# A change to a kernel

A Trainium2 kernel in raw Bass. Each change is traced through the code before it is run; then its result is given, and at the end why.

## The inputs

From the reference program:

~~~python
kernel_name = 'mk_conv_seq_d2_conv_nchw256_r2_6fe9de'
~~~

The reference program's inputs, by name, type and shape:

~~~text
x: float32 [8, 128, 32, 32]
L0_conv_norm_w: float32 [128]
L0_conv_norm_b: float32 [128]
L0_conv_wq: float32 [128, 128]
L0_conv_bq: float32 [128]
L0_conv_wk: float32 [128, 128]
L0_conv_bk: float32 [128]
L0_conv_wv: float32 [128, 128]
L0_conv_bv: float32 [128]
L0_conv_wp: float32 [128, 128]
L0_conv_bp: float32 [128]
L1_conv_w1: float32 [49, 32]
L1_conv_b1: float32 [32]
L1_conv_w2: float32 [32, 3]
L1_conv_b2: float32 [3]
L1_conv_wr: float32 [128, 128]
~~~

## The kernel

This version passes the check below. Parts that the changes do not touch are left out, as marked.

~~~python
from contextlib import ExitStack
import numpy as np
import concourse.bass as bass
from concourse import mybir
F32 = mybir.dt.float32
F32R = mybir.dt.float32r
ALU = mybir.AluOpType
ACT = mybir.ActivationFunctionType
AX = mybir.AxisListType
B, C, SIDE = 8, 128, 32
N = SIDE * SIDE
P = 128
HALF = 512
TILES = N // P
GROUPS = 16
GN_EPS = 1e-6
SCALE = float(C) ** -0.5
# ... lines 18 to 65 left out
def halves(t):
# ... lines 67 to 69 left out
    hi = short(t)
    return hi, short(t - hi)
def thirds(t, hi, lo):
    t[0:NF], t[K_MID:K_MID + NF], t[K_LO:K_LO + NF] = hi, lo, hi
def shape_tables():
# ... lines 75 to 83 left out
    for a in range(-r, r + 1):
# ... lines 85 to 88 left out
        o.append(z.T @ (dft.conj().T @ wrapped @ dft) @ z)
# ... lines 90 to 111 left out
    for c in range(2):
        for hl in range(16):
            for a in range(NZ):
                for q in range(NZ):
                    v = z[16 * c + hl, a]
                    syn[hl * NZ + q, T_PR + c * P + a * NZ + q] = v
                    for half in (0, LO):
                        syn[half + a * NZ + q, T_EX + c * CH + hl * NZ + q] = -v
# ... lines 120 to 132 left out
    for i, (a, b) in enumerate(taps):
# ... lines 134 to 146 left out
def attention_filter_kernel(nc, x, norm_w, norm_b, wq, bq, wk, bk, wv, bv, wp, bp, w1, b1, w2, b2,
                            wr, xt, anh, anl, syh, syl, gam, misc, out):
    x_v = x.rearrange("b c h w -> b c (h w)")
    out_v = out.rearrange("b c h w -> c b (h w)")
    with ExitStack() as ctx:
        def sb(name, shape, dt=F32):
            return ctx.enter_context(nc.sbuf_tensor(name, shape, dt))
        def sem(name):
            return ctx.enter_context(nc.semaphore(name))
        X = sb("X", [P, B * N])
        T = sb("T", [P, N])
        XTF = sb("XTF", [P, N])
        HNH, HNL = sb("HNH", [P, N], F32R), sb("HNL", [P, N], F32R)
        QK = sb("QK", [P, 4 * N], F32R)
        QH, QL, KH, KL = (QK[:, i * N:(i + 1) * N] for i in range(4))
        VH, VL = sb("VH", [P, TILES, P], F32R), sb("VL", [P, TILES, P], F32R)
        E = sb("E", [P, 4 * N])
        ETH = sb("ETH", [P, 2 * TILES * HALF], F32R)
        ETL = sb("ETL", [P, 2 * TILES * HALF], F32R)
        XTH, XTL = sb("XTH", [P, TILES, P], F32R), sb("XTL", [P, TILES, P], F32R)
        R = sb("R", [P, B * UR])
        ANH, ANL = sb("ANH", [P, UW], F32R), sb("ANL", [P, UW], F32R)
        MISC = sb("MISC", [P, M_END])
        WRAW = E[:, 0:5 * P].rearrange("p (i c) -> p i c", i=5)
        WT = E[:, 5 * P:9 * P].rearrange("p (i c) -> p i c", i=4)
        WPT = E[:, 9 * P:10 * P]
        WH, WL = sb("WH", [P, 4, P], F32R), sb("WL", [P, 4, P], F32R)
        VEC = sb("VEC", [P, 6])
# ... lines 175 to 180 stand in the diff
        GA, GB = sb("GA", [P, 1]), sb("GB", [P, 1])
        GAO = sb("GAO", [P, 1])
        MINUS_HALF, ONE = sb("MINUS_HALF", [P, 1]), sb("ONE", [P, 1])
        HALF_POWER = sb("HALF_POWER", [P, 1])
        UNUSED = sb("UNUSED", [P, 1])
        NMX, RS, RI = sb("NMX", [P, 2]), sb("RS", [P, 4]), sb("RI", [P, 4])
        W1, B1, W2 = sb("W1", [NK, HID]), sb("B1", [HID, 1]), sb("W2", [HID, 3])
        B2 = sb("B2", [NK, 3])
        C25, W1S, HIDV = sb("C25", [NF, B]), sb("W1S", [NF, HID]), sb("HIDV", [HID, B])
        ML = sb("ML", [NK, ML_END, B])
# ... lines 191 to 193 left out
        def images(k):
            return slice(BATCHES[k][0], BATCHES[k][0] + BATCHES[k][1])
        K = sb("K", [NK, B])
        K3 = sb("K3", [K_ROWS, 2 * B], F32R)
        PS = ctx.enter_context(nc.psum_tensor("PS", [P, 8 * HALF], F32))
        eye = MISC[:, M_EYE:M_EYE + P]
        avg = MISC[:, M_AVG:M_AVG + P]
        QI, KI, VI, RI_ = 0, 1, 2, 3
        def s_bank(t):
            return PS[:, (t % 2) * N:(t % 2 + 1) * N]
        def bank(i, n=HALF, parts=P):
            return PS[0:parts, i * HALF:i * HALF + n]
        ET_BANK, PV_BANK, MISC_BANK = 4, 6, 7
# ... lines 207 to 212 stand in the diff
        def carve(n):
            a = at[0]
            at[0] += n
            return ETH[:, a:a + n], ETL[:, a:a + n]
        SYH, SYL = carve(T_END)
        SYL = SYL[:, 0:T_COS]
        RTH, RTL = carve(4 * P)
        V3 = carve(P)[0]
        KB = carve(P)[0]
# ... lines 222 to 227 stand in the diff
        R3S = XTF[0:NK, 4 * P:5 * P]
        G3S = XTF[0:NK, 7 * P:8 * P]
        GC = XTF[0:CH, 5 * P:5 * P + B * 4 * NZ]
# ... lines 231 to 237 stand in the diff
            p_s v_mx a_exp v_ri g_scl p_tr a_hi v_lo
            p_pv v_x1 g_x1 p_xt a_xh v_xl p_u a_ur
            g_m2 g_mag p_c25 v_c25 p_hid v_hid p_par v_par v_ml v_n2 g_nr a_lam v_ex a_ex p_sum v_k
            p_k3 a_k3 v_k3 g_g3z p_g v_g
# ... lines 242 to 245 left out
        def passes(hi1, lo1, hi2, lo2):
            return ((hi1, hi2), (hi1, lo2), (lo1, hi2))
# ... lines 248 to 257 left out
        def is_later(n):
            return not isinstance(n, int) or n > 0
        @block.sync
        def _(sp):
# ... lines 262 to 264 left out
            sp.wait_ge(s["d_vec"], 16 * 6)
# ... lines 266 to 271 left out
            for b in range(1, B):
                sp.dma_start(X[:, b * N:(b + 1) * N], x_v[b]).then_inc(s["d_xs"], 16)
# ... lines 274 to 277 left out
            with sp.Fori(0, B - 1) as b:
                sp.wait_ge(s["v_o"], 2 * b + 2)
                sp.dma_start(out_v[:, bass.ds(b, 1), :], X[:, bass.ds(b * N, N)])\
                    .then_inc(s["d_out"], 16)
            for h in range(2):
                half = slice(h * HALF, (h + 1) * HALF)
                sp.wait_ge(s["v_o"], 2 * (B - 1) + h + 1)
                sp.dma_start(out_v[:, B - 1, half], X[:, (B - 1) * N + h * HALF:][:, 0:HALF])\
# ... lines 286 to 288 left out
        def _(pe):
            def mm(o, a, b_, start, stop):
                return pe.matmul(o, a, b_, start=start, stop=stop)
            pe.wait_ge(s["d_misc"], 16)
            def group_norm_mean(n, bk_):
                pe.wait_ge(s["v_st"], 3 * n + 3)
                mm(bank(bk_)[:, GN1_AT:GN1_AT + 1], avg, MV[:, 0:1], True, True)\
                    .then_inc(s["p_gn1"], 1)
            def group_norm_variance(n, bk_):
                pe.wait_ge(s["v_gn"], 6 * n + 2)
                mm(bank(bk_)[:, GN2_AT:GN2_AT + 1], avg, GD[:], True, True).then_inc(s["p_gn2"], 1)
            group_norm_mean(0, PV_BANK)
            pe.wait_ge(s["d_w"], 16 * 3)
            pe.wait_ge(s["d_w2"], 16 * 2)
            for slot, i in enumerate((0, 1, 3, 4)):
                ins = pe.transpose(bank(MISC_BANK)[:, slot * P:(slot + 1) * P], WRAW[:, i, :], eye)
            ins.then_inc(s["p_wt"], 1)
            group_norm_variance(0, PV_BANK)
            pe.wait_ge(s["v_wpt"], 1)
            pe.wait_ge(s["v_gn"], 3)
            pe.wait_ge(s["d_vec"], 16 * 6)
            mm(bank(PV_BANK)[:, 0:P], WRAW[:, 2, :], WPT, True, True)
# ... lines 311 to 323 stand in the diff
                                                      HNH[:, h * HALF:(h + 1) * HALF],
# ... lines 325 to 337 stand in the diff
                                 r[:, h * HALF:(h + 1) * HALF], n == 0, n == 2)
                ins.then_inc(s["p_s"], 1)
            def transposes(b, t):
                pe.wait_ge(s["g_scl"], TILES * b + t + 1)
                for k in range(2):
                    if is_later(b) or t > 0:
                        pe.wait_ge(s["v_lo"], 2 * (TILES * b + t) + k - 1)
                    for j in range(4):
                        c0 = (t % 4) * N + (4 * k + j) * P
                        ins = pe.transpose(bank(ET_BANK + k)[:, j * P:(j + 1) * P],
                                           E[:, c0:c0 + P], eye)
                    ins.then_inc(s["p_tr"], 1)
            def values(b, h, c, pv=PV_BANK):
                if c == 0:
                    pe.wait_ge(s["v_lo"], 16 * b + 8 * h + 8)
                    if pv == PV_BANK and (is_later(b) or h > 0):
# ... lines 354 to 358 left out
                for j in (2 * c, 2 * c + 1):
                    e0 = (h * TILES + j) * HALF
                    for n, (a, r) in enumerate(passes(VH[:, j, :], VL[:, j, :],
                                                      ETH[:, e0:e0 + HALF], ETL[:, e0:e0 + HALF])):
                        ins = mm(bank(pv), a, r, j == 0 and n == 0, j == TILES - 1 and n == 2)
# ... lines 364 to 367 left out
            def out_project(p, h, nxt):
                pe.wait_ge(s["v_ol"], 2 * p + h + 1)
                if h == 0:
                    if is_later(p):
                        pe.wait_ge(s["a_ur"], p)
                else:
                    pe.wait_ge(s["v_xl"], 2 * p + 1)
                    if nxt:
                        pe.wait_ge(s["v_gn"], 6 * p + 15)
                d_ = slice(h * HALF, (h + 1) * HALF)
                for n, (a, r) in enumerate(passes(WH[:, VI, :], WL[:, VI, :],
                                                  HNH[:, d_], HNL[:, d_])):
                    ins = mm(bank(MISC_BANK), a, r, n == 0, n == 2)
                ins.then_inc(s["p_op"], 1)
            def x1_transposes(p, h):
                pe.wait_ge(s["v_x1"], 2 * p + h + 1)
                for j in range(4):
                    c0 = h * HALF + j * P
                    ins = pe.transpose(bank(MISC_BANK)[:, j * P:(j + 1) * P], T[:, c0:c0 + P], eye)
                ins.then_inc(s["p_xt"], 1)
            def features(t, o):
                start, width, at = ana_cols(t)
                cols = slice(start, start + width)
                for n, (a, r) in enumerate(passes(XTH[:, t, :], XTL[:, t, :],
# ... lines 392 to 401 left out
            def rt(n):
                pe.wait_ge(s["g_rst"], 2 * n + 2)
                if is_later(n):
# ... lines 405 to 407 left out
                for i, c in enumerate((1, 2, 3, 0)):
# ... lines 409 to 411 left out
            def r3(n, after_mix=True):
# ... lines 413 to 417 left out
                for c in range(2):
                    w = slice(T_PR + c * P, T_PR + (c + 1) * P)
                    d_ = slice((2 + c) * P, (3 + c) * P)
                    for a, r in passes(SYH[0:CH, w], SYL[0:CH, w], RTH[0:CH, d_], RTL[0:CH, d_]):
                        ins = mm(bank(5)[:, 0:P], a, r, m == 0, m == 5)
                        m += 1
                ins.then_inc(s["p_r3"], 1)
            def v3(n):
                pe.wait_ge(s["a_r3"], n + 1)
                pe.wait_ge(s["a_g3s"], n + 1)
                mm(bank(5)[:, P:2 * P], G3S, R3S, True, True).then_inc(s["p_v3"], 1)
            def vt(n):
                pe.wait_ge(s["v_gl"], n + 1)
                for i in range(4):
                    d_ = slice(i * P, (i + 1) * P)
                    g = slice(i * CH, (i + 1) * CH)
                    jobs = list(passes(GH[0:CH, g], GL[0:CH, g], RTH[0:CH, d_], RTL[0:CH, d_]))
                    if i >= 2:
                        if i == 2:
                            pe.wait_ge(s["v_v3l"], n + 1)
                        w = slice(T_EX + (i - 2) * CH, T_EX + (i - 1) * CH)
                        jobs += [(SYH[:, w], V3), (SYL[0:NK, w], V3[0:NK, :])]
                    for m, (a, r) in enumerate(jobs):
                        ins = mm(bank(6)[0:CH, d_], a, r, m == 0, m == len(jobs) - 1)
                ins.then_inc(s["p_vt"], 1)
            def khat(n, h):
# ... lines 444 to 446 left out
                if is_later(n):
                    pe.wait_ge(s["a_kh2"], 2 * n + h - 1)
                w = slice(T_COS + h * HALF, T_COS + (h + 1) * HALF)
                mm(bank(2 + h), KB[0:K_ROWS, :], SYH[0:K_ROWS, w], True, True)\
                    .then_inc(s["p_kh"], 1)
            def z(b, h):
# ... lines 453 to 456 left out
                d_ = slice((2 + h) * P, (3 + h) * P)
                for a, r in passes(VTH[0:CH, d_], VTL[0:CH, d_], SYH[0:CH, T_U2:T_U2 + HALF],
                                   SYL[0:CH, T_U2:T_U2 + HALF]):
                    jobs.append((bank(h), a, r))
                w = slice(T_U1 + h * 256, T_U1 + (h + 1) * 256)
                grid = bank(h).rearrange("c (h w) -> c h w", w=SIDE)
                for i in range(2):
                    d_ = slice(i * P, (i + 1) * P)
                    for a, r in passes(VTH[0:CH, d_], VTL[0:CH, d_], SYH[0:CH, w], SYL[0:CH, w]):
                        jobs.append((grid[:, :, 16 * i:16 * (i + 1)], a,
                                     r.rearrange("c (h w) -> c h w", w=16)))
                for m, (o, a, r) in enumerate(jobs):
                    ins = mm(o, a, r, m == 0, m == len(jobs) - 1)
                ins.then_inc(s["p_z"], 1)
            def mix(b, h, last=False):
# ... lines 472 to 475 left out
                if is_later(b):
                    pe.wait_ge(s["v_o"], 2 * b + h - 1)
                d_ = slice(h * HALF, (h + 1) * HALF)
                for m, (a, r) in enumerate(passes(WH[:, RI_, :], WL[:, RI_, :],
                                                  ZH[:, d_], ZL[:, d_])):
                    ins = mm(bank(MIX_BANK[h]), a, r, m == 0, m == 2)
                ins.then_inc(s["p_o"], 1)
# ... lines 483 to 491 stand in the diff
                    if cur:
                        if t >= 2:
                            pe.wait_ge(s["a_exp"], TILES * b + t - 1)
# ... lines 495 to 509 left out
                            values(p, 1, 1)
                            x1_transposes(p, 0)
                        if t == 4:
                            values(p, 1, 2)
# ... lines 514 to 519 stand in the diff
                    if t == 4:
                        if prev:
                            pe.wait_ge(s["v_xl"], 2 * p + 1)
                        if cur:
# ... lines 524 to 526 left out
                        elif cur:
# ... lines 528 to 532 left out
                    if t == 6:
# ... lines 534 to 537 left out
                        if cur:
                            if not prev:
                                pe.wait_ge(s["v_w1s"], 1)
                            values(b, 0, 0)
                    if t == 7:
                        if prev:
                            x1_transposes(p, 1)
                        if cur:
# ... lines 546 to 551 stand in the diff
                    project(b + 1, KI, "p_k", N)
                if prev:
                    analysis(p)
            def centre(k):
                pe.wait_ge(s["g_mag"], k + 1)
                o = bank(BATCHES[k][2])
                for i, b in enumerate(range(B)[images(k)]):
                    ins = mm(o[0:NF, i:i + 1], R[:, b * UR + UO + 2 * CH + NF:b * UR + UO + UA],
                             MISC[:, M_MEAN:M_MEAN + 1], True, True)
                ins.then_inc(s["p_c25"], 1)
            def hidden(k):
                _, n, at_, _, _ = BATCHES[k]
                pe.wait_ge(s["v_c25"], k + 1)
                mm(bank(at_)[0:HID, HID_AT:HID_AT + n], W1S[:], C25[:, images(k)], True, True)\
                    .then_inc(s["p_hid"], 1)
            def parameters(k):
                _, n, at_, _, _ = BATCHES[k]
                pe.wait_ge(s["v_hid"], k + 1)
                for j in range(3):
                    ins = mm(bank(at_)[0:NK, PAR_AT + j * n:PAR_AT + (j + 1) * n],
# ... lines 572 to 574 left out
            def kernel_sum(k):
                _, n, _, at_, _ = BATCHES[k]
                pe.wait_ge(s["a_ex"], k + 1)
                mm(bank(at_)[0:NK, SUM_AT:SUM_AT + n], MISC[0:NK, M_ONES:M_ONES + NK],
                   ML[:, ML_K, images(k)], True, True).then_inc(s["p_sum"], 1)
            def kernel_thirds(k):
                _, n, _, at_, _ = BATCHES[k]
                pe.wait_ge(s["v_k"], k + 1)
                for g, w in enumerate((M_SEL, M_SELT)):
                    ins = mm(bank(at_)[0:K_ROWS, K3_AT + g * n:K3_AT + (g + 1) * n],
                             MISC[0:NK, w:w + K_ROWS], K[:, images(k)], True, True)
                ins.then_inc(s["p_k3"], 1)
            def borders(k, part):
# ... lines 588 to 593 left out
                for i in range(BORDER_PARTS[part], BORDER_PARTS[part + 1]):
                    if i < 2 * NZ:
                        ins = mm(bank(at_)[0:CH, g_at + i * 2 * n:g_at + (i + 1) * 2 * n],
                                 GAMR[:, i * CH:(i + 1) * CH], k3, True, True)
                    else:
                        c = i - 2 * NZ
                        ins = mm(bank(at_)[0:NK, G3_AT + c * n:G3_AT + (c + 1) * n],
# ... lines 601 to 638 left out
            def step(i, more):
# ... lines 640 to 643 left out
                if more:
                    r3(i + 1, after_mix=is_later(i))
# ... lines 646 to 675 left out
                    pe.wait_ge(s["v_k3"], 2)
                if i == 3:
                    pe.wait_ge(s["v_g"], 6)
                mix(i, 1, last=more == 0)
# ... lines 680 to 686 stand in the diff
                act.dma_start(VEC[:, i:i + 1], v.rearrange("(c a) -> c a", a=1))\
                    .then_inc(s["d_vec"], 16)
# ... lines 689 to 698 stand in the diff
            def value_hi(b, k, prev):
                act.wait_ge(s["d_xt"], 16 * b + 16)
                if prev and k == 0:
                    act.wait_ge(s["p_vf"], b)
                if prev and k == 1:
                    act.wait_ge(s["p_pv"], 2 * b)
                act.activation(VH[:, 4 * k:4 * k + 4, :], xt_half(k), ACT.Copy)\
                    .then_inc(s["a_vh"], 1)
            def out_hi(p, h, pv=PV_BANK):
                act.wait_ge(s["p_pv"], 2 * p + h + 1)
# ... lines 709 to 723 stand in the diff
                               bias=NMX[:, t % 2:t % 2 + 1],
                               accum_out=RS[:, t % 4:t % 4 + 1]).then_inc(s["a_exp"], 1)
            def et_hi(b, t):
                h, i = t // 4, t % 4
                et = ETH[:, :].rearrange("p (h j n) -> p h j n", h=2, j=TILES)
                for k in range(2):
                    act.wait_ge(s["p_tr"], 2 * (TILES * b + t) + k + 1)
                    act.activation(et[:, h, 4 * k:4 * k + 4, i * P:(i + 1) * P],
                                   bank(ET_BANK + k).rearrange("p (j n) -> p j n", j=4),
                                   ACT.Copy).then_inc(s["a_hi"], 1)
            def misc_hi(dst, done, n, out_sem):
                act.wait_ge(s[done], n)
                act.activation(dst, bank(MISC_BANK).rearrange("p (j n) -> p j n", j=4), ACT.Copy)\
                    .then_inc(s[out_sem], 1)
            def k_hi(n):
# ... lines 739 to 743 left out
                act.activation(KB[0:K_ROWS, :], K3[:, col:col + 1].bitcast(F32)
                               .broadcast_to([K_ROWS, P]), ACT.Copy).then_inc(s["a_kbh"], 1)
            def g_hi(n):
                act.wait_ge(s["v_gf"], n + 1)
                if is_later(n):
                    act.wait_ge(s["p_vt"], n)
                act.activation(GH[0:CH, :], GF[0:CH, :], ACT.Copy).then_inc(s["a_gh"], 1)
            def khat_copy(n, h):
                act.wait_ge(s["p_kh"], 2 * n + h + 1)
                if is_later(n):
                    act.wait_ge(s["g_kx"], 2 * n + h - 1)
                act.activation(KHAT[:, h * HALF:(h + 1) * HALF], bank(2 + h), ACT.Copy)\
                    .then_inc(s["a_kh2"], 1)
            def copy(dst, src, done, n, out_sem):
                act.wait_ge(s[done], n)
                act.activation(dst, src, ACT.Copy).then_inc(s[out_sem], 1)
            def z_hi(b, h):
                d_ = slice(h * HALF, (h + 1) * HALF)
                copy(ZH[:, d_], ZF[:, d_], "v_z", 2 * b + h + 1, "a_zh")
# ... lines 763 to 766 left out
            def g3_copy(n):
# ... lines 768 to 771 left out
                act.activation(G3S.rearrange("p (s c) -> p s c", s=2)[:, :, 0:NK],
                               G3C[:, n * NK:(n + 1) * NK].rearrange("p (s c) -> p s c", s=1)
                               .broadcast_to([NK, 2, NK]), ACT.Copy).then_inc(s["a_g3s"], 1)
            def v3_hi(n):
                copy(V3, bank(5)[:, P:2 * P], "p_v3", n + 1, "a_v3h")
            def vt_hi(n):
                copy(VTH[0:CH, :], bank(6, HALF, CH), "p_vt", n + 1, "a_vth")
# ... lines 779 to 787 stand in the diff
                    if cur and t >= 2:
                        et_hi(b, t - 2)
                    if prev and t == 1:
                        et_hi(p, 7)
# ... lines 792 to 807 left out
                if nxt:
                    project_hi(QH, 0, BQS[:, 0:1], "p_q", "a_qh", b + 1)
                    project_hi(KH, N, VEC[:, 3:4], "p_k", "a_kh", b + 1)
# ... lines 811 to 814 left out
            def features_copy(p, at_):
                act.wait_ge(s["p_u"], p + 1)
                act.activation(R[:, bass.ds(p * UR, UR)], bank(at_, UR), ACT.Copy)\
# ... lines 818 to 822 left out
            def kernel_exp(k):
                act.wait_ge(s["v_ex"], k + 1)
                act.activation(ML[:, ML_K, images(k)], ML[:, ML_E, images(k)], ACT.Exp,
                               scale=-1.0).then_inc(s["a_ex"], 1)
            def thirds_hi(k):
                b0, n, _, at_, _ = BATCHES[k]
                act.wait_ge(s["p_k3"], k + 1)
                act.activation(K3[:, 2 * b0:2 * (b0 + n)],
                               bank(at_)[0:K_ROWS, K3_AT:K3_AT + 2 * n], ACT.Copy)\
# ... lines 832 to 883 left out
        def _(dve):
            TT, TS, STT = dve.tensor_tensor, dve.tensor_scalar, dve.scalar_tensor_tensor
            def stats(n):
                for h in range(2):
                    dve.bn_stats(STAT[:, 6 * h:6 * h + 6], X[:, bass.ds(n * N + h * HALF, HALF)])\
                        .then_inc(s["v_st"], 1)
                dve.wait_ge(s["v_st"], 3 * n + 2)
            def stats_end():
                dve.bn_aggr(MV[:], STAT[:]).then_inc(s["v_st"], 1)
            def group_norm_a(n, bk_):
                dve.wait_ge(s["p_gn1"], n + 1)
                TT(GM[:], bank(bk_)[:, GN1_AT:GN1_AT + 1], MV[:, 0:1], ALU.subtract)\
                    .then_inc(s["v_gn"], 1)
                dve.wait_ge(s["v_gn"], 6 * n + 1)
                TS(GD[:], GM[:], GM[:, 0:1], MV[:, 1:2], ALU.mult, ALU.add)\
                    .then_inc(s["v_gn"], 1)
            def group_norm_b(n, bk_):
                dve.wait_ge(s["p_gn2"], n + 1)
                TS(GS[:], bank(bk_)[:, GN2_AT:GN2_AT + 1], GN_EPS, None, ALU.add)\
                    .then_inc(s["v_gn"], 1)
            def group_norm_c(n):
                if is_later(n):
                    dve.wait_ge(s["v_gao"], n)
                    dve.wait_ge(s["p_bv"], n)
                dve.wait_ge(s["g_gn"], n + 1)
                TS(GA[:], GD[:], VEC[:, 0:1], None, ALU.mult).then_inc(s["v_gn"], 1)
                dve.wait_ge(s["v_gn"], 6 * n + 4)
                TS(GS[:], GM[:], MV[:, 0:1], GA[:, 0:1], ALU.add, ALU.mult)\
                    .then_inc(s["v_gn"], 1)
                dve.wait_ge(s["v_gn"], 6 * n + 5)
                TS(GB[:], GS[:], -1.0, VEC[:, 1:2], ALU.mult, ALU.add).then_inc(s["v_gn"], 1)
                dve.wait_ge(s["v_gn"], 6 * n + 6)
            def bias_of(n):
# ... lines 917 to 955 stand in the diff
                    dve.wait_ge(s[done], 2 * b + h + 1)
# ... lines 957 to 962 stand in the diff
                    .then_inc(s["v_mx"], 1)
            def row_sum(b, t):
                dve.wait_ge(s["a_exp"], TILES * b + t + 1)
                dve.reciprocal(RI[:, t % 4:t % 4 + 1], RS[:, t % 4:t % 4 + 1])\
                    .then_inc(s["v_ri"], 1)
            def et_lo(b, t):
                h, i = t // 4, t % 4
                etl, eth = (e[:, :].rearrange("p (h j n) -> p h j n", h=2, j=TILES)
                            for e in (ETL, ETH))
                for k in range(2):
                    dve.wait_ge(s["a_hi"], 2 * (TILES * b + t) + k + 1)
                    part = (slice(None), h, slice(4 * k, 4 * k + 4), slice(i * P, (i + 1) * P))
                    TT(etl[part], bank(ET_BANK + k).rearrange("p (j n) -> p j n", j=4),
                       eth[part].bitcast(F32), ALU.subtract).then_inc(s["v_lo"], 1)
            def misc_lo(lo, hi, done, n, out_sem):
                dve.wait_ge(s[done], n)
                TT(lo, bank(MISC_BANK).rearrange("p (j n) -> p j n", j=4), hi.bitcast(F32),
                   ALU.subtract).then_inc(s[out_sem], 1)
            def out_lo(p, h, pv=PV_BANK):
                d_ = slice(h * HALF, (h + 1) * HALF)
                dve.wait_ge(s["a_oh"], 2 * p + h + 1)
                STT(out=HNL[:, d_], in0=bank(pv), scalar=GAO[:, 0:1],
                    in1=HNH[:, d_].bitcast(F32), op0=ALU.mult, op1=ALU.subtract)\
                    .then_inc(s["v_ol"], 1)
            def residual(p, h):
# ... lines 988 to 990 left out
                STT(out=T[:, h * HALF:(h + 1) * HALF], in0=bank(MISC_BANK),
                    scalar=BV[:, bass.ds(p, 1)], in1=X[:, bass.ds(p * N + h * HALF, HALF)],
                    op0=ALU.add, op1=ALU.add).then_inc(s["v_x1"], 1)
            def lo(dst, full, hi, done, n, out_sem):
                dve.wait_ge(s[done], n)
                TT(dst, full, hi.bitcast(F32), ALU.subtract).then_inc(s[out_sem], 1)
            def g_full(n):
                if is_later(n):
                    dve.wait_ge(s["v_gl"], n)
                gc = GC[:, bass.ds(n * 4 * NZ, 4 * NZ)]
                TT(GF[0:CH, :].rearrange("p (c w q) -> p c w q", c=4, w=16),
                   gc.rearrange("p (c a q) -> p c a q", c=4, a=1).broadcast_to([CH, 4, 16, NZ]),
                   MISC[0:CH, M_MASK:M_MASK + 16].rearrange("p (c w q) -> p c w q", c=1, q=1)
                   .broadcast_to([CH, 4, 16, NZ]), ALU.mult).then_inc(s["v_gf"], 1)
# ... lines 1005 to 1013 left out
            def z_sum(b, h):
                d_ = slice(h * HALF, (h + 1) * HALF)
                dve.wait_ge(s["p_z"], 2 * b + h + 1)
                dve.wait_ge(s["g_kx"], 2 * b + h + 1)
                if is_later(b):
                    dve.wait_ge(s["g_zl"], 2 * b + h - 1)
                TT(ZF[:, d_], bank(h), KX[:, d_], ALU.add).then_inc(s["v_z"], 1)
            def z_lo_last(h):
                d_ = slice(h * HALF, (h + 1) * HALF)
                lo(ZL[:, d_], ZF[:, d_], ZH[:, d_], "a_zh", 2 * (B - 1) + h + 1, "v_zl")
            def result(b, h):
                dve.wait_ge(s["p_o"], 2 * b + h + 1)
                xs = X[:, bass.ds(b * N + h * HALF, HALF)]
                TT(xs, bank(MIX_BANK[h]), xs, ALU.add).then_inc(s["v_o"], 1)
# ... lines 1028 to 1035 stand in the diff
                    if prev and t == 4:
                        misc_lo(XTL[:, 0:4, :], XTH[:, 0:4, :], "a_xh", 2 * p + 1, "v_xl")
                    if cur and t == 6:
                        if prev:
                            dve.wait_ge(s["v_ol"], 2 * b)
                        dve.tensor_copy(GAO[:], GA[:]).then_inc(s["v_gao"], 1)
# ... lines 1042 to 1045 left out
                    if nxt and t == 6:
                        group_norm_c(b + 1)
# ... lines 1048 to 1053 left out
                    if nxt and t == 2:
                        dve.wait_ge(s["d_xs"], 16 * (B - 1))
                        stats(b + 1)
                    if nxt and t == 5:
                        group_norm_b(b + 1, MISC_BANK)
# ... lines 1059 to 1073 left out
                        group_norm_a(b + 1, MISC_BANK)
                    if prev and t == 5:
                        out_lo(p, 1)
                    if nxt and t == 6:
                        hn(b + 1)
                    if prev and t == 6:
                        residual(p, 1)
                    if not prev and t == 3:
                        dve.wait_ge(s["p_w1s"], 1)
                        dve.tensor_copy(W1S[:], bank(PV_BANK)[0:NF, W1S_AT:W1S_AT + HID])\
                            .then_inc(s["v_w1s"], 1)
                    if not nxt and t == 6:
                        mlp_size(0)
                        mlp_norm(0)
# ... lines 1088 to 1096 left out
                if nxt:
                    project_lo(QL, QH, 0, BQS[:, 0:1], "a_qh", "v_ql", b + 1)
                    project_lo(KL, KH, N, VEC[:, 3:4], "a_kh", "v_kl", b + 1)
# ... lines 1100 to 1109 left out
            def hidden_copy(k):
                _, n, at_, _, _ = BATCHES[k]
                dve.wait_ge(s["p_hid"], k + 1)
                TS(HIDV[:, images(k)], bank(at_)[0:HID, HID_AT:HID_AT + n], B1[:, 0:1], 0.0,
                   ALU.add, ALU.max).then_inc(s["v_hid"], 1)
            of = [0]
            def m(i, n=1):
                return ML[:, i:i + n, images(of[0])]
            def wide(i, n):
                return m(i).broadcast_to([NK, n, BATCHES[of[0]][1]])
            def params(k):
                _, n, at_, _, _ = BATCHES[k]
                of[0] = k
                dve.wait_ge(s["p_par"], k + 1)
                for j, row in enumerate((ML_P, ML_P + 1, ML_P2)):
                    ins = TS(m(row), bank(at_)[0:NK, PAR_AT + j * n:PAR_AT + (j + 1) * n]
                             .rearrange("p (a b) -> p a b", a=1), B2[:, j:j + 1], None, ALU.add)
# ... lines 1127 to 1131 left out
            def mlp_size(k):
                of[0] = k
                small(STT(out=m(ML_ABS, 2), in0=m(ML_P, 2), scalar=-1.0, in1=m(ML_P, 2),
                          op0=ALU.mult, op1=ALU.max))
                settle()
                small(TT(m(ML_BIG), m(ML_ABS), m(ML_ABS + 1), ALU.max))
                settle()
                small(TS(m(ML_TINY), m(ML_BIG), 1e-36, None, ALU.is_lt))
                small(TS(m(ML_RB), m(ML_BIG), 1e-36, None, ALU.max))
# ... lines 1141 to 1143 left out
            def mlp_norm(k):
                of[0] = k
                small(TT(m(ML_S, 4), m(ML_P, 4), wide(ML_RB, 4), ALU.mult))
                settle()
                p1 = ML[:, ML_S + 1:ML_S + 4:2, images(k)]
                small(TT(p1, p1, wide(ML_TINY, 2), ALU.add))
                settle()
                small(TT(m(ML_SQ, 2), m(ML_S, 2), m(ML_S, 2), ALU.mult))
                settle()
                TT(m(ML_N2), m(ML_SQ), m(ML_SQ + 1), ALU.add).then_inc(s["v_n2"], 1)
            def mlp_sign(k):
                of[0] = k
                small(TS(m(ML_GE), m(ML_S + 1), 0.0, None, ALU.is_lt))
                small(TS(m(ML_GE + 1), m(ML_S + 1), 0.0, None, ALU.is_ge))
                small(TS(m(ML_SGN), m(ML_S), 0.0, None, ALU.is_ge))
                settle()
                small(TS(m(ML_SGN), m(ML_SGN), 2.0, -1.0, ALU.mult, ALU.add))
                settle()
            def mlp_angle(k):
                of[0] = k
                dve.wait_ge(s["g_nr"], k + 1)
                small(TT(m(ML_M), m(ML_A + 1), m(ML_NR), ALU.add))
                settle()
                small(TT(m(ML_D), m(ML_M), m(ML_A), ALU.subtract))
                small(TT(m(ML_NN), m(ML_M), m(ML_M), ALU.mult))
                settle()
                small(TT(m(ML_SC, 2), m(ML_GE, 2), wide(ML_D, 2), ALU.mult))
                small(TT(m(ML_NN), m(ML_NN), m(ML_SQ), ALU.add))
                settle()
                small(TT(m(ML_SC, 2), m(ML_SC, 2), wide(ML_A, 2), ALU.add))
                small(dve.reciprocal(m(ML_RN), m(ML_NN)))
                settle()
                small(TT(m(ML_SC), m(ML_SC), m(ML_SGN), ALU.mult))
                settle()
            def mlp_axes(k):
                of[0] = k
                x_, y_ = MISC[0:NK, M_XY:M_XY + 1], MISC[0:NK, M_XY + 1:M_XY + 2]
                small(TS(m(ML_UV, 2), m(ML_SC, 2), x_, None, ALU.mult))
                dve.wait_ge(s["a_lam"], k + 1)
                small(TS(m(ML_L2), m(ML_LAM), KEPS, None, ALU.add))
                settle()
                small(STT(out=m(ML_UV), in0=m(ML_SC + 1), scalar=y_, in1=m(ML_UV), op0=ALU.mult,
                          op1=ALU.subtract))
                small(STT(out=m(ML_UV + 1), in0=m(ML_SC), scalar=y_, in1=m(ML_UV + 1),
                          op0=ALU.mult, op1=ALU.add))
                small(dve.reciprocal(m(ML_L2), m(ML_L2)))
                settle()
            def mlp_exponent(k):
                of[0] = k
                small(STT(out=m(ML_LAM, 2), in0=m(ML_LAM, 2), scalar=2.0, in1=m(ML_LAM, 2),
# ... lines 1194 to 1201 left out
                TT(m(ML_E), m(ML_UV), m(ML_UV + 1), ALU.add).then_inc(s["v_ex"], 1)
            def kernel_of(k):
# ... lines 1204 to 1211 left out
                TT(K[:, images(k)], ML[:, ML_K, images(k)], ML[:, ML_RS, images(k)], ALU.mult)\
# ... lines 1213 to 1302 left out
        def _(pool):
            TT = pool.tensor_tensor
            pool.memset(MINUS_HALF[:], -0.5).then_inc(s["g_one"], 1)
            pool.memset(ONE[:], 1.0).then_inc(s["g_one"], 1)
            pool.memset(HALF_POWER[:], 0.5).then_inc(s["g_half"], 1)
            pool.wait_ge(s["g_half"], 1)
            pool.memset(UNUSED[:], 0.0).then_inc(s["g_zero"], 1)
            pool.memset(GAO[:], 1.0).then_inc(s["g_x1"], 1)
            pool.wait_ge(s["g_one"], 1)
            def rstd(n):
                pool.wait_ge(s["v_gn"], 6 * n + 3)
                TT(GD[:], GS[:], MINUS_HALF[:], ALU.pow).then_inc(s["g_gn"], 1)
            def hn_lo(b):
                pool.wait_ge(s["a_hh"], b + 2)
                for h in range(2):
                    d_ = slice(h * HALF, (h + 1) * HALF)
                    TT(HNL[:, d_], XTF[:, d_], HNH[:, d_].bitcast(F32), ALU.subtract)\
                        .then_inc(s["g_hl"], 1)
            def value_lo(b, k):
# ... lines 1322 to 1328 stand in the diff
                TT(e, e, RI[:, t % 4:t % 4 + 1].broadcast_to([P, N]), ALU.mult)\
                    .then_inc(s["g_scl"], 1)
            def keep_x1(p, h):
                pool.wait_ge(s["v_x1"], 2 * p + h + 1)
                pool.tensor_copy(X[:, bass.ds(p * N + h * HALF, HALF)],
                                 T[:, h * HALF:(h + 1) * HALF]).then_inc(s["g_x1"], 1)
            def rst(n):
                if is_later(n):
# ... lines 1337 to 1344 left out
            def k_x1(n, h):
                d_ = slice(h * HALF, (h + 1) * HALF)
                pool.wait_ge(s["a_kh2"], 2 * n + h + 1)
                if is_later(n):
                    pool.wait_ge(s["v_z"], 2 * n + h - 1)
                TT(KX[:, d_], KHAT[:, d_], X[:, bass.ds(n * N + h * HALF, HALF)], ALU.mult)\
                    .then_inc(s["g_kx"], 1)
            def z_lo(b, h):
                d_ = slice(h * HALF, (h + 1) * HALF)
                pool.wait_ge(s["a_zh"], 2 * b + h + 1)
                TT(ZL[:, d_], ZF[:, d_], ZH[:, d_].bitcast(F32), ALU.subtract)\
                    .then_inc(s["g_zl"], 1)
            def image(b, cur, prev, nxt):
                p = b - 1
                for t in range(TILES):
# ... lines 1360 to 1370 left out
                    if nxt and t == 5:
                        rstd(b + 1)
                    if not nxt and t == 7:
                        root(0)
                    if cur:
                        scale(b, t)
# ... lines 1377 to 1383 left out
            def magnitude(k):
                pool.wait_ge(s["a_ur"], BATCHES[k][0] + BATCHES[k][1])
                f = FR[:, images(k), :]
                TT(f, f, f, ALU.mult).then_inc(s["g_m2"], 1)
                pool.wait_ge(s["g_m2"], 3 * k + 1)
                TT(f[:, :, 0:NF], f[:, :, 0:NF], f[:, :, NF:2 * NF], ALU.add)\
# ... lines 1390 to 1394 left out
                TT(f[:, :, NF:2 * NF], f[:, :, 0:NF],
                   HALF_POWER[:].rearrange("p (a b) -> p a b", a=1)
                   .broadcast_to([P, BATCHES[k][1], NF]), ALU.pow).then_inc(s["g_mag"], 1)
            def root(k):
                pool.wait_ge(s["v_n2"], k + 1)
                TT(ML[:, ML_NR, images(k)], ML[:, ML_N2, images(k)],
# ... lines 1401 to 1449 left out
~~~

## The check

Each version is built for the chip and then run in the instruction-level simulator with its race detector on. The run must end, and the outputs must be finite and agree with the reference within bounds. A version can fail by a data race, a semaphore race, a deadlock, NaN or inf, wrong values, a read of memory that it has not written, or a refusal by the build. The simulator fills memory that was never written with NaN and refuses most reads of bytes that still belong to an earlier tile. The race detector takes semaphore waits and drains, with what follows from them, as order. Queue order serves between TensorE's matmuls and transposes, except in the row-tile case below; on another engine it does not order a compute instruction's write after an earlier compute instruction's read, whatever the distance. It also counts as data races, when nothing orders them, two engines on one PSUM bank and 32-partition quadrant, reads included; two matmuls from different row tiles of one tiling mode into one bank and quadrant; and two Pool instructions in which different Q7 cores both read or both write the same 16 partitions, the cores being counted from each operand's start partition. A wait on an engine's compute instruction covers its earlier compute instructions. Most reads of SBUF or PSUM bytes last written under another tensor's name are refused, padding included.

## Change 1, to the kernel above

~~~diff
--- before.py
+++ after.py
@@ -175,6 +175,7 @@
         WVF = sb("WVF", [P, P])
         BQS, BVP = sb("BQS", [P, 1]), sb("BVP", [P, 1])
         BV = sb("BV", [P, B])
+        BQK0 = sb("BQK0", [P, 2])
         STAT = sb("STAT", [P, 12])
         MV = sb("MV", [P, 2])
         GM, GD, GS = sb("GM", [P, 1]), sb("GD", [P, 1]), sb("GS", [P, 1])
@@ -207,6 +208,7 @@
         PAR_AT, SUM_AT, K3_AT, HID_AT = 32, 64, 96, 120
         G_AT, G3_AT = 128, 192
         GN1_AT, GN2_AT, GN3_AT, W1S_AT = 256, 288, 304, 320
+        BQK_AT = 384
         LAST_PV_BANK, LAST_U_BANK = 0, 1
         MIX_BANK = (5, 7)
         at = [0]
@@ -222,6 +224,7 @@
         GH, GL = carve(4 * CH)
         VTH, VTL = carve(4 * P)
         ZH, ZL = carve(N)
+        W0H, W0L = (e[:, 0:2 * P].rearrange("p (i c) -> p i c", i=2) for e in (ETH, ETL))
         GAMR, GAM3R = QK[0:K_ROWS, 0:GAM], QK[0:K_ROWS, GAM:GAM + NK * NK]
         KHAT, KX, ZF, GF = E[:, 0:N], E[:, N:2 * N], E[:, 2 * N:3 * N], E[:, 3 * N:3 * N + 4 * CH]
         RST = XTF[:, 0:4 * P]
@@ -231,7 +234,7 @@
         G3C = E[0:NK, 3 * N + 4 * CH:3 * N + 4 * CH + B * NK]
         names = """
             d_x0 d_xs d_xt d_w d_w2 d_vec d_misc d_ana d_syn d_mlp d_gam d_out
-            g_one g_half g_zero p_wt v_wpt v_wt p_bvp v_bvp v_bqs a_wh v_wl p_w1s v_w1s a_root
+            d_x0b g_x0l v_wvf p_gb v_bq0 v_wl0 a_wh0 g_one g_half g_zero p_wt v_wpt v_wt p_bvp v_bvp v_bqs a_wh v_wl p_w1s v_w1s a_root
             v_st p_gn1 p_gn2 v_gn g_gn v_t a_hh v_hl g_hl
             p_q a_qh v_ql p_k a_kh v_kl p_vf a_vh g_vl
             a_oh v_ol p_op p_bv v_bv v_gao
@@ -311,13 +314,13 @@
             mm(bank(PV_BANK)[:, P:P + 1], WPT, VEC[:, 4:5], True, True).then_inc(s["p_bvp"], 1)
             def group_norm_bias(n):
                 pe.wait_ge(s["v_gn"], 6 * n + 6)
+                if not is_later(n):
+                    pe.wait_ge(s["v_wvf"], 1)
                 mm(bank(MISC_BANK)[:, GN3_AT:GN3_AT + 1], WVF[:], GB[:], True, True)\
                     .then_inc(s["p_bv"], 1)
             def project(of, w, done, base):
                 for h in range(2):
-                    if base == 0 and not is_later(of):
-                        pe.wait_ge(s["v_hl"], h + 1)
-                    elif base == 0:
+                    if base == 0:
                         pe.wait_ge(s["g_hl"], 2 * of + h - 1)
                     o = PS[:, base + h * HALF:base + (h + 1) * HALF]
                     for n, (a, r) in enumerate(passes(WH[:, w, :], WL[:, w, :],
@@ -325,13 +328,36 @@
                                                       HNL[:, h * HALF:(h + 1) * HALF])):
                         ins = mm(o, a, r, n == 0, n == 2)
                     ins.then_inc(s[done], 1)
+            def project_first(w, done, base, h):
+                bk_ = base + h * HALF
+                d_ = slice(h * HALF, (h + 1) * HALF)
+                pe.wait_ge(s["a_wh0"], 1)
+                pe.wait_ge(s["a_hh"], h + 1)
+                for n, (a, r) in enumerate(passes(W0H[:, w, :], W0L[:, w, :],
+                                                  HNH[:, d_], HNL[:, d_])):
+                    if n == 1:
+                        pe.wait_ge(s["g_x0l"], h + 1)
+                    if n == 2:
+                        pe.wait_ge(s["v_wl0"], w + 1)
+                    ins = mm(PS[:, bk_:bk_ + HALF], a, r, n == 0, n == 2)
+                ins.then_inc(s[done], 1)
+            def bias_first():
+                pe.wait_ge(s["v_gn"], 6)
+                for w in (QI, KI):
+                    ins = mm(bank(ET_BANK + 1)[:, BQK_AT + w:BQK_AT + w + 1], WT[:, w, :], GB[:],
+                             True, True)
+                ins.then_inc(s["p_gb"], 1)
             def scores(b, t):
                 q0 = slice(t * P, (t + 1) * P)
                 for n, (a, r) in enumerate(passes(QH[:, q0], QL[:, q0], KH, KL)):
-                    if t == 0 and n == 0:
+                    if t == 0 and n == 0 and not is_later(b):
+                        pe.wait_ge(s["v_kl"], 2)
+                    elif t == 0 and n == 0:
                         pe.wait_ge(s["v_ql"], 2 * b + 2)
                         pe.wait_ge(s["a_kh"], 2 * b + 2)
-                    if t == 0 and n == 1:
+                    if t == 1 and n == 0 and not is_later(b):
+                        pe.wait_ge(s["v_ql"], 2)
+                    if t == 0 and n == 1 and is_later(b):
                         pe.wait_ge(s["v_kl"], 2 * b + 2)
                     for h in range(2):
                         ins = mm(s_bank(t)[:, h * HALF:(h + 1) * HALF], a,
@@ -483,9 +509,11 @@
             def image(b, cur, prev, nxt):
                 p = b - 1
                 if not prev:
-                    pe.wait_ge(s["v_wl"], 1)
-                    project(0, QI, "p_q", 0)
-                    project(0, KI, "p_k", N)
+                    project_first(QI, "p_q", N, 0)
+                    bias_first()
+                    project_first(KI, "p_k", 0, 0)
+                    project_first(KI, "p_k", 0, 1)
+                    project_first(QI, "p_q", N, 1)
                 for t in range(TILES):
                     if prev and t == 0:
                         values(p, 0, 2)
@@ -514,6 +542,7 @@
                     else:
                         if t == 3:
                             pe.wait_ge(s["d_mlp"], 16 * 4)
+                            pe.wait_ge(s["v_bvp"], 1)
                             mm(bank(PV_BANK)[0:NF, W1S_AT:W1S_AT + HID],
                                MISC[0:NK, M_SEL:M_SEL + NF], W1[:], True, True)\
                                 .then_inc(s["p_w1s"], 1)
@@ -546,6 +575,8 @@
                             values(b, 0, 1)
                 transposes(b, 6)
                 if nxt:
+                    if not prev:
+                        pe.wait_ge(s["v_wl"], 1)
                     pe.wait_ge(s["a_exp"], TILES * b + TILES - 1)
                     project(b + 1, QI, "p_q", 0)
                     pe.wait_ge(s["a_exp"], TILES * b + TILES)
@@ -680,7 +711,8 @@
             synthesis(step)
         @block.scalar
         def _(act):
-            act.dma_start(X[:, 0:N], x_v[0]).then_inc(s["d_x0"], 16)
+            for done, half in (("d_x0", slice(0, HALF)), ("d_x0b", slice(HALF, N))):
+                act.dma_start(X[:, half], x_v[0][:, half]).then_inc(s[done], 16)
             for i, w in ((3, wp), (2, wv)):
                 act.dma_start(WRAW[:, i, :], w).then_inc(s["d_w2"], 16)
             for i, v in enumerate((norm_w, norm_b, bq, bk, bv, bp)):
@@ -689,10 +721,8 @@
             act.wait_ge(s["g_one"], 2)
             act.wait_ge(s["g_zero"], 1)
             act.activation(UNUSED[:], ONE[:], ACT.Exp).then_inc(s["a_root"], 1)
-            act.wait_ge(s["v_wt"], 4)
-            act.activation(WH[:], WT, ACT.Copy).then_inc(s["a_wh"], 1)
             def hn_hi(b, prev):
-                act.wait_ge(s["v_t"], b + 2)
+                act.wait_ge(s["v_t"], b)
                 if prev:
                     act.wait_ge(s["p_op"], 2 * b - 2)
                 act.activation(HNH[:], XTF[:], ACT.Copy).then_inc(s["a_hh"], 1)
@@ -709,15 +739,26 @@
                 act.activation(HNH[:, h * HALF:(h + 1) * HALF], bank(pv), ACT.Identity,
                                scale=GAO[:, 0:1]).then_inc(s["a_oh"], 1)
             for h in range(2):
-                act.wait_ge(s["v_t"], h + 1)
-                act.activation(HNH[:, h * HALF:(h + 1) * HALF], T[:, h * HALF:(h + 1) * HALF],
+                act.wait_ge(s["d_x0b" if h else "d_x0"], 16)
+                act.activation(HNH[:, h * HALF:(h + 1) * HALF], X[:, h * HALF:(h + 1) * HALF],
                                ACT.Copy).then_inc(s["a_hh"], 1)
+            act.wait_ge(s["v_wt"], 2)
+            act.wait_ge(s["v_gn"], 4)
+            act.activation(W0H, WT[:, 0:2, :], ACT.Identity, scale=GA[:, 0:1])\
+                .then_inc(s["a_wh0"], 1)
+            act.wait_ge(s["v_wt"], 4)
+            act.activation(WH[:], WT, ACT.Copy).then_inc(s["a_wh"], 1)
             def project_hi(dst, base, bias, done, out_sem, b):
                 for h in range(2):
                     act.wait_ge(s[done], 2 * b + h + 1)
                     act.activation(dst[:, h * HALF:(h + 1) * HALF],
                                    PS[:, base + h * HALF:base + (h + 1) * HALF], ACT.Identity,
                                    bias=bias).then_inc(s[out_sem], 1)
+            def project_hi_first(dst, base, i, done, out_sem, h):
+                act.wait_ge(s[done], h + 1)
+                act.activation(dst[:, h * HALF:(h + 1) * HALF],
+                               PS[:, base + h * HALF:base + (h + 1) * HALF], ACT.Identity,
+                               bias=BQK0[:, i:i + 1]).then_inc(s[out_sem], 1)
             def exp(b, t):
                 act.wait_ge(s["v_mx"], TILES * b + t + 1)
                 act.activation(E[:, (t % 4) * N:(t % 4 + 1) * N], s_bank(t), ACT.Exp,
@@ -779,9 +820,11 @@
             def image(b, cur, prev, nxt):
                 p = b - 1
                 if not prev:
-                    act.wait_ge(s["v_bqs"], 1)
-                    project_hi(QH, 0, BQS[:, 0:1], "p_q", "a_qh", b)
-                    project_hi(KH, N, VEC[:, 3:4], "p_k", "a_kh", b)
+                    act.wait_ge(s["v_bq0"], 2)
+                    project_hi_first(QH, N, 0, "p_q", "a_qh", 0)
+                    project_hi_first(KH, 0, 1, "p_k", "a_kh", 0)
+                    project_hi_first(KH, 0, 1, "p_k", "a_kh", 1)
+                    project_hi_first(QH, N, 0, "p_q", "a_qh", 1)
                 for t in range(TILES):
                     if prev and t == 4:
                         misc_hi(XTH[:, 0:4, :], "p_xt", 2 * p + 1, "a_xh")
@@ -917,39 +960,45 @@
                 dve.wait_ge(s["p_bv"], n + 1)
                 TT(BV[:, n:n + 1] if isinstance(n, int) else BV[:, bass.ds(n, 1)],
                    bank(MISC_BANK)[:, GN3_AT:GN3_AT + 1], BVP[:], ALU.add).then_inc(s["v_bv"], 1)
-            dve.wait_ge(s["d_x0"], 16)
-            stats(0)
+            for h in range(2):
+                dve.wait_ge(s["d_x0b" if h else "d_x0"], 16)
+                dve.bn_stats(STAT[:, 6 * h:6 * h + 6], X[:, h * HALF:(h + 1) * HALF])\
+                    .then_inc(s["v_st"], 1)
+            dve.wait_ge(s["v_st"], 2)
             stats_end()
             group_norm_a(0, PV_BANK)
             dve.wait_ge(s["p_wt"], 1)
             mb = bank(MISC_BANK)
             dve.tensor_copy(WPT, mb[:, 2 * P:3 * P]).then_inc(s["v_wpt"], 1)
+            group_norm_b(0, PV_BANK)
             TS(WT[:, QI, :], mb[:, 0:P], SCALE, None, ALU.mult).then_inc(s["v_wt"], 1)
             dve.tensor_copy(WT[:, KI, :], mb[:, P:2 * P]).then_inc(s["v_wt"], 1)
+            dve.wait_ge(s["d_vec"], 16 * 6)
+            group_norm_c(0)
+            dve.wait_ge(s["a_wh0"], 1)
+            for i in range(2):
+                STT(out=W0L[:, i, :], in0=WT[:, i, :], scalar=GA[:, 0:1],
+                    in1=W0H[:, i, :].bitcast(F32), op0=ALU.mult, op1=ALU.subtract)\
+                    .then_inc(s["v_wl0"], 1)
             dve.tensor_copy(WT[:, RI_, :], mb[:, 3 * P:4 * P]).then_inc(s["v_wt"], 1)
-            group_norm_b(0, PV_BANK)
             dve.wait_ge(s["p_bvp"], 1)
             dve.tensor_copy(WT[:, VI, :], bank(PV_BANK)[:, 0:P]).then_inc(s["v_wt"], 1)
-            dve.tensor_copy(WVF[:], bank(PV_BANK)[:, 0:P])
-            dve.wait_ge(s["d_vec"], 16 * 6)
+            TS(BQS[:], VEC[:, 2:3], SCALE, None, ALU.mult).then_inc(s["v_bqs"], 1)
+            dve.wait_ge(s["v_bqs"], 1)
+            dve.wait_ge(s["p_gb"], 1)
+            for i, b_ in enumerate((BQS[:], VEC[:, 3:4])):
+                TT(BQK0[:, i:i + 1], bank(ET_BANK + 1)[:, BQK_AT + i:BQK_AT + i + 1], b_, ALU.add)\
+                    .then_inc(s["v_bq0"], 1)
+            dve.tensor_copy(WVF[:], bank(PV_BANK)[:, 0:P]).then_inc(s["v_wvf"], 1)
             TT(BVP[:], bank(PV_BANK)[:, P:P + 1], VEC[:, 5:6], ALU.add).then_inc(s["v_bvp"], 1)
-            TS(BQS[:], VEC[:, 2:3], SCALE, None, ALU.mult).then_inc(s["v_bqs"], 1)
-            group_norm_c(0)
+            def weights_lo():
+                dve.wait_ge(s["a_wh"], 1)
+                TT(WL[:], WT, WH[:].bitcast(F32), ALU.subtract).then_inc(s["v_wl"], 1)
+                dve.wait_ge(s["v_bvp"], 1)
             def hn(b):
                 dve.wait_ge(s["g_vl"], 2 * b)
                 TS(XTF[:], X[:, bass.ds(b * N, N)], GA[:], GB[:],
                    ALU.mult, ALU.add).then_inc(s["v_t"], 1)
-            for h in range(2):
-                d_ = slice(h * HALF, (h + 1) * HALF)
-                TS(T[:, d_], X[:, d_], GA[:], GB[:], ALU.mult, ALU.add).then_inc(s["v_t"], 1)
-            dve.wait_ge(s["a_wh"], 1)
-            TT(WL[:], WT, WH[:].bitcast(F32), ALU.subtract).then_inc(s["v_wl"], 1)
-            for h in range(2):
-                d_ = slice(h * HALF, (h + 1) * HALF)
-                dve.wait_ge(s["a_hh"], h + 1)
-                TT(HNL[:, d_], T[:, d_], HNH[:, d_].bitcast(F32), ALU.subtract)\
-                    .then_inc(s["v_hl"], 1)
-            dve.wait_ge(s["v_bvp"], 1)
             def project_lo(dst, hi, base, bias, done, out_sem, b):
                 for h in range(2):
                     d_ = slice(h * HALF, (h + 1) * HALF)
@@ -957,6 +1006,12 @@
                     STT(out=dst[:, d_], in0=PS[:, base + h * HALF:base + (h + 1) * HALF],
                         scalar=bias, in1=hi[:, d_].bitcast(F32), op0=ALU.add, op1=ALU.subtract)\
                         .then_inc(s[out_sem], 1)
+            def project_lo_first(dst, hi, base, i, done, out_sem, h):
+                d_ = slice(h * HALF, (h + 1) * HALF)
+                dve.wait_ge(s[done], h + 1)
+                STT(out=dst[:, d_], in0=PS[:, base + h * HALF:base + (h + 1) * HALF],
+                    scalar=BQK0[:, i:i + 1], in1=hi[:, d_].bitcast(F32), op0=ALU.add,
+                    op1=ALU.subtract).then_inc(s[out_sem], 1)
             def row_max(b, t):
                 dve.wait_ge(s["p_s"], TILES * b + t + 1)
                 dve.tensor_reduce(NMX[:, t % 2:t % 2 + 1], s_bank(t), AX.X, ALU.max, negate=True)\
@@ -1028,8 +1083,12 @@
             def image(b, cur, prev, nxt):
                 p = b - 1
                 if not prev:
-                    project_lo(QL, QH, 0, BQS[:, 0:1], "a_qh", "v_ql", b)
-                    project_lo(KL, KH, N, VEC[:, 3:4], "a_kh", "v_kl", b)
+                    dve.wait_ge(s["v_bq0"], 2)
+                    project_lo_first(QL, QH, N, 0, "a_qh", "v_ql", 0)
+                    project_lo_first(KL, KH, 0, 1, "a_kh", "v_kl", 0)
+                    project_lo_first(KL, KH, 0, 1, "a_kh", "v_kl", 1)
+                    project_lo_first(QL, QH, N, 0, "a_qh", "v_ql", 1)
+                    weights_lo()
                 for t in range(TILES):
                     if prev and t == 3:
                         residual(p, 0)
@@ -1322,7 +1381,13 @@
                 pool.wait_ge(s["a_vh"], 2 * b + k + 1)
                 TT(VL[:, 4 * k:4 * k + 4, :], xt_half(k),
                    VH[:, 4 * k:4 * k + 4, :].bitcast(F32), ALU.subtract).then_inc(s["g_vl"], 1)
-            rstd(0)
+            for h in range(2):
+                d_ = slice(h * HALF, (h + 1) * HALF)
+                pool.wait_ge(s["a_hh"], h + 1)
+                TT(HNL[:, d_], X[:, d_], HNH[:, d_].bitcast(F32), ALU.subtract)\
+                    .then_inc(s["g_x0l"], 1)
+                if h == 0:
+                    rstd(0)
             def scale(b, t):
                 pool.wait_ge(s["v_ri"], TILES * b + t + 1)
                 e = E[:, (t % 4) * N:(t % 4 + 1) * N]
~~~

### Trace

1. The diff, in order.
 - Buffers: `BQK0` [P,2]; `BQK_AT`=384; `W0H`/`W0L` view columns 0:256 of `ETH`/`ETL`; seven semaphores are added.
 - PE: `group_norm_bias(0)` waits `v_wvf`; `project` always uses `g_hl`; `project_first`, `bias_first` (bank 5, columns 384 and 385) and new `scores` waits appear; image 0 runs Q0, bias, K0, K1, Q1. W1S gains `v_bvp`, and the first `project(b + 1)` gains `v_wl`.
 - ACT: X loads in two halves; HNH comes from raw X; W0H is WT·GA; `hn_hi` waits `v_t` at b; `project_hi_first` uses BQK0.
 - DVE: halved stats, reordered setup, W0L, BQK0, `weights_lo`, `project_lo_first`; the T, HNL and v_hl code goes.
 - Pool: HNL halves are made around `rstd(0)`.

2. Is the algebra intact? WT has the input channel on its partitions. `scale=GA[:, 0:1]` multiplies each input channel, so W0·x equals W·(GA·x). `bias_first` adds WT·GB. WT[QI] carries SCALE and so does BQS; K takes unscaled WT and `VEC[:, 3:4]`. W0L is WT·GA minus W0H, and HNL is X minus HNH. The sum is the former projection, split a little differently.

3. Setup as a dependency chain. DVE: v_st 1, 2, then 3 from `bn_aggr`; PE p_gn1; DVE v_gn 1, 2; p_wt; v_wpt. `group_norm_b` needs p_gn2, which PE issues after `v_gn` 2 and its transposes, before `v_wpt`. That gives v_gn 3. Pool first needs a_hh 1, which needs only d_x0 (after the memset semaphores), then `rstd(0)` gives g_gn 1. DVE reaches v_gn 4, 5, 6. ACT has v_wt 2 and v_gn 4 and gives a_wh0. DVE writes both halves of W0L (v_wl0 1, 2). Nothing there waits on a later item of its own chain.

4. Can ACT's `v_wt` 4 hang against DVE's `p_gb`? v_wt 3 and 4 need p_bvp, issued by PE before `project_first` once v_gn 3, v_wpt and d_vec hold. PE then does Q0 with a_wh0, a_hh 1, g_x0l 1, v_wl0 1, and the bias with v_gn 6. p_gb depends on no ACT instruction after a_wh0. DVE then makes v_bq0 2, and ACT has passed `a_wh` by v_wt 4. No cycle.

5. Is WT ready and still present for `bias_first`? PE passed `a_wh0`, and ACT had waited v_wt 2, so QI and KI are written. GB is covered by `v_gn` 6. WT occupies E columns 640:1152, and exp(0,0) writes 0:1024. ACT reads WT for WH and DVE for WL; `weights_lo` waits a_wh 1 and precedes row_max on DVE, and exp waits `v_mx`. PE's read precedes p_s, which row_max awaits. All readers are before the overwrite, through semaphores.

6. Same-engine reads on DVE of what DVE wrote need a wait or an explicit drain, because the Trainium skill's VectorE page says the automatic DRAIN after each op does not make a read-after-write safe. STT on W0L reads GA (v_gn 6 awaited at the end of `group_norm_c`) and WT (through a_wh0). BQS is read after `v_bqs` 1. BQK0 is read after `v_bq0` 2. BVP has v_bvp awaited in `weights_lo`. Closed one by one.

7. Projection banks. Base N, h=0 is bank 2; K is banks 0 and 1; Q1 is bank 3; bias is bank 5. ACT reads bank 2 after p_q 1, then 0 and 1 after p_k 1 and 2, then 3 after p_q 2. DVE reads each only after a_qh or a_kh reaches that count. For bank 5, PE goes on to banks 0, 1, 3 while DVE reads, and transposes(0,0) reaches bank 5 only after g_scl 1, which follows v_ri, a_exp and v_mx, behind DVE's read.

8. Does score 0 overwrite a projection being read? scores(0,0) writes banks 0 and 1 after `v_kl` 2. DVE issued Q0's lo before K's, and a wait covers earlier ones, so QL and QH columns 0:512 are ready. scores(0,1) writes banks 2 and 3 after `v_ql` 2, which follows DVE's read of bank 3 and, through a_qh 2, ACT's. Tiles 4 to 7 use the second half of Q, also ready by then. The dropped n==1 wait is subsumed.

9. Banks 6 and 7. DVE now reads bank 6 late (WVF, BVP). PE's printed W1S write there waits `v_bvp` 1; values(0,0,0) comes after v_w1s. Bank 7 is read for the RI copy before `v_wvf`, and `group_norm_bias(0)` waits v_wvf 1, which also makes WVF ready. Its call site is left out, but PE's image starts with the firsts, so p_gb is already issued.

10. ETH reuse: et_hi(0,0) writes columns 0:128 of block 0 over W0H after p_tr 1. PE's reads of W0H and W0L precede that. DVE's reads of W0H are behind v_wl0 1 and 2, which PE waited for. et_lo follows a_hi. The view keeps the tensor name, so no read crosses names.

11. Removed waits and counts. For b=1: v_t is 1 where `hn_hi` wants b=1; a_hh is 3 where `hn_lo` wants 3; g_hl then is 1, 2 where `project` wants 1, 2. HNH is rewritten after hn(1) at DVE t=6, behind p_s and so behind PE's reads; Pool's HNH reads are behind g_x0l, which PE waited for. T's first printed write is now `residual`, before x1_transposes and keep_x1, both on v_x1.

12. X halves: DVE waits d_x0 and d_x0b itself; Pool's X reads follow a_hh 1 and 2, and ACT waited for the matching DMA. Other uses of d_x0 in left-out lines are not judged.

13. GA and GB are rewritten in `group_norm_c(1)`. DVE waited a_wh0 for ACT's GA read and p_gb for PE's GB read; p_bv 1 is awaited as well. BQS for image 1 on ACT is covered by v_bq0 2, after DVE's v_bqs wait. WH and WL for project(1) are covered by `v_wl` 1, itself behind a_wh.

14. Legality: Pool touches SBUF only; GA as ACT scale is a [P,1] operand; matmul outputs fit one bank; the two bias columns are separate single-matmul groups, so the second start clears bits without harming column 384's data. `BQK0` adds 8 bytes per partition of data.

15. Weighing: no fault is found. The riskiest access is scores(0,1) overwriting banks 2 and 3, closed by `pe.wait_ge(s["v_ql"], 2)`; next is the late read of bank 6, closed by `v_bvp`. What remains is the left-out call sites. The forecast is a pass.

Verdict before the run: it passes the check (chance of passing: 87 in 100).

### Result

The version passed the check.

## Why change 1 passed

A near version failed with a semaphore race:

~~~text
SemaphoreRace: DVE (I-2374) waits for semaphore $100 d_x0 >= 16, which can be met by Activation (I-1795) (incremented it to 16) and also by Activation (I-1796) (incremented it to 32): on hardware the wait may pass after either.
~~~

From that version to this one (the hunks that bear on the fault; 7 others are left out):

~~~diff
--- before.py
+++ after.py
@@ -235,5 +235,5 @@
         names = """
             d_x0 d_xs d_xt d_w d_w2 d_vec d_misc d_ana d_syn d_mlp d_gam d_out
-            g_x0l v_wvf p_gb v_bq0 v_wl0 a_wh0 g_one g_half g_zero p_wt v_wpt v_wt p_bvp v_bvp v_bqs a_wh v_wl p_w1s v_w1s a_root
+            d_x0b g_x0l v_wvf p_gb v_bq0 v_wl0 a_wh0 g_one g_half g_zero p_wt v_wpt v_wt p_bvp v_bvp v_bqs a_wh v_wl p_w1s v_w1s a_root
             v_st p_gn1 p_gn2 v_gn g_gn v_t a_hh v_hl g_hl
             p_q a_qh v_ql p_k a_kh v_kl p_vf a_vh g_vl
@@ -712,7 +712,6 @@
         @block.scalar
         def _(act):
-            for h in range(2):
-                half = slice(h * HALF, (h + 1) * HALF)
-                act.dma_start(X[:, half], x_v[0][:, half]).then_inc(s["d_x0"], 16)
+            for done, half in (("d_x0", slice(0, HALF)), ("d_x0b", slice(HALF, N))):
+                act.dma_start(X[:, half], x_v[0][:, half]).then_inc(s[done], 16)
             for i, w in ((3, wp), (2, wv)):
                 act.dma_start(WRAW[:, i, :], w).then_inc(s["d_w2"], 16)
@@ -741,5 +740,5 @@
                                scale=GAO[:, 0:1]).then_inc(s["a_oh"], 1)
             for h in range(2):
-                act.wait_ge(s["d_x0"], 16 * h + 16)
+                act.wait_ge(s["d_x0b" if h else "d_x0"], 16)
                 act.activation(HNH[:, h * HALF:(h + 1) * HALF], X[:, h * HALF:(h + 1) * HALF],
                                ACT.Copy).then_inc(s["a_hh"], 1)
@@ -963,5 +962,5 @@
                    bank(MISC_BANK)[:, GN3_AT:GN3_AT + 1], BVP[:], ALU.add).then_inc(s["v_bv"], 1)
             for h in range(2):
-                dve.wait_ge(s["d_x0"], 16 * h + 16)
+                dve.wait_ge(s["d_x0b" if h else "d_x0"], 16)
                 dve.bn_stats(STAT[:, 6 * h:6 * h + 6], X[:, h * HALF:(h + 1) * HALF])\
                     .then_inc(s["v_st"], 1)
~~~

The most fragile point is the split load of image 0. Two DMAs are in flight from the ACT queue, and their readers want the halves one at a time. This version gives each its own semaphore: `for done, half in (("d_x0", slice(0, HALF)), ("d_x0b", slice(HALF, N)))`. ACT and DVE both wait with `wait_ge(s["d_x0b" if h else "d_x0"], 16)`, so the value 16 can only mean that half has landed in full.

The near version incremented `d_x0` from both DMAs and waited `16 * h + 16`. The message names that pair: DVE I-2374 waits for `d_x0 >= 16`, which Activation I-1795 or I-1796 can meet. The deciding rule is in the message and in the Trainium skill's DMA page: each engine's share finishes independently, completion is not FIFO per issuing engine, and two DMAs in flight that share a semaphore can fill each other's count. There `bn_stats` or the HNH copy could have read a half that was still partly unwritten.

Pool reads X only after `a_hh`, so it inherits the per-half order. In the kernel before the change one DMA carried all of image 0, so `d_x0` had a single source.

On a chip. No chip run of this version is shown, and a pass in the simulator leaves that open.

The trace in hindsight. The forecast was right. Step 12 touches the deciding place, "DVE waits d_x0 and d_x0b itself", but never asks whether one wait could be met by two DMAs, so the main risk was closed without its rule.

Step 4 is false in "v_wt 3 and 4 need p_bvp": the RI copy that raises `v_wt` to 3 stands before `dve.wait_ge(s["p_bvp"], 1)`, so only 4 needs it. Its conclusion of no cycle stands.

Step 12 leaves readers of `d_x0` in left-out lines open, and step 9 leaves the call site of `group_norm_bias` open; the pass settles both for the checker.

To carry over. When one DMA is split so that readers can start on the first part, check that each part in flight has its own semaphore, since a wait for 16 on a shared one can be met by either DMA's increments.
